# A change to a kernel

A Trainium2 kernel in Tile for eight cores. Each change is traced through the code before it is run; then its result is given, and at the end why.

## The inputs

From the reference program:

~~~python
kernel_name = 'mk_conv_preact_d2_conv_nhwc256_r2_291665'
_drawn_inputs = setup_float32
def setup_float32(seed: int=0):
    np.random.seed(seed)
    _w = jnp.asarray
    def _rec_inputs():
        import jax
        import jax.numpy as jnp
        _gk = jax.random.key(0)
        x = 7.22e-05 + 1 * jax.random.normal(jax.random.fold_in(_gk, 1), (32, 32, 32, 128), jnp.float32)
        return x
    x = _rec_inputs()
    def _L0_conv_setup():
        import jax, jax.numpy as jnp
        import numpy as np
        B, V, H, CIN, S = (32, 32, 32, 128, 128)
        key = jax.random.key(0)
        k1, k2 = jax.random.split(key)
        x = jax.random.normal(k1, (B, V, H, CIN), dtype=jnp.float32)
        accumulators = jax.random.uniform(k2, (V, H, CIN, S), dtype=jnp.float32, minval=0.1, maxval=1.1)
        return {'x': x, 'accumulators': accumulators}
    _L0_conv_all = _L0_conv_setup()
    _L0_conv_in = {k: v for k, v in _L0_conv_all.items() if k in ('accumulators',)}
    del _L0_conv_all
    def _L1_conv_setup():
        import jax, jax.numpy as jnp
        import numpy as np
        NEG_SLOPE = 0.01
        LN_EPS = 1e-05
        L2_EPS = 1e-12
        key = jax.random.key(0)
        ks = jax.random.split(key, 8)
        B, T, N, C = (16, 32, 32, 128)
        local_feat = jax.random.normal(ks[0], (B, T, N, C), dtype=jnp.float32)
        global_feat = jax.random.normal(ks[1], (B, C), dtype=jnp.float32)
        pos = jax.random.normal(ks[2], (B, T * N, 3), dtype=jnp.float32)
        adj_w = jax.random.normal(ks[3], (C, C), dtype=jnp.float32) * (1.0 / np.sqrt(C))
        affine_w = jax.random.normal(ks[4], (C, C), dtype=jnp.float32) * np.sqrt(2.0 / C)
        affine_b = jnp.zeros((C,), dtype=jnp.float32)
        ln_g = jnp.ones((C,), dtype=jnp.float32)
        ln_b = jnp.zeros((C,), dtype=jnp.float32)
        return {'local_feat': local_feat, 'global_feat': global_feat, 'pos': pos, 'adj_w': adj_w, 'affine_w': affine_w, 'affine_b': affine_b, 'ln_g': ln_g, 'ln_b': ln_b}
    _L1_conv_all = _L1_conv_setup()
    _L1_conv_in = {k: v for k, v in _L1_conv_all.items() if k in ('global_feat', 'pos', 'adj_w', 'affine_w', 'affine_b', 'ln_g', 'ln_b')}
    del _L1_conv_all
    return {'x': x, 'L0_conv_accumulators': _L0_conv_in['accumulators'], 'L1_conv_global_feat': _L1_conv_in['global_feat'], 'L1_conv_pos': _L1_conv_in['pos'], 'L1_conv_adj_w': _L1_conv_in['adj_w'], 'L1_conv_affine_w': _L1_conv_in['affine_w'], 'L1_conv_affine_b': _L1_conv_in['affine_b'], 'L1_conv_ln_g': _L1_conv_in['ln_g'], 'L1_conv_ln_b': _L1_conv_in['ln_b']}
def setup_float32(seed=0):
    import zlib
    import numpy as np
    out = dict(_drawn_inputs(seed))
    spreads = {'L1_conv_affine_b': (0.0, 0.1), 'L1_conv_ln_g': (1.0, 0.2), 'L1_conv_ln_b': (0.0, 0.1)}
    factors = {}
    for name, (base, spread) in spreads.items():
        noise = np.random.default_rng([zlib.crc32(name.encode()), seed]).standard_normal(out[name].shape)
        drawn = base * np.exp(spread * noise) if base else spread * noise
        out[name] = jnp.asarray(drawn.astype(out[name].dtype))
    for name, factor in factors.items():
        out[name] = (out[name] * factor).astype(out[name].dtype)
    return out
def setup_inputs():
    return {k: jnp.asarray(v).astype(jnp.bfloat16) for k, v in setup_float32(0).items()}
~~~

## The kernel

This version passes the check below. Parts that the changes do not touch are left out, as marked.

~~~python
import numpy as np
from concourse import mybir
import concourse.bass as bass
from concourse.libnrt import PhysicalAddress
from concourse.replica_groups import get_dma_mask_from_physical, logical_to_physical_core_id
BF = mybir.dt.bfloat16
F = mybir.dt.float32
ALU = mybir.AluOpType
ACT = mybir.ActivationFunctionType
AX = mybir.AxisListType
ENG = mybir.EngineType
G8 = [list(range(8))]
RB = 14.667662567
CB = 2.0 ** -8
LN2 = 0.6931471805599453
def input_shard_spec():
    a = ("core_a", "core_b", "hbm")
    return {
        "x": (None, a, None, None),
        "L0_conv_accumulators": (a, None, None, None),
    }
def kernel(tc, ins, outs):
# ... lines 23 to 30 left out
    with es:
        const = es.enter_context(tc.sbuf_pool(name="const", bufs=1))
        main = es.enter_context(tc.sbuf_pool(name="main", bufs=1))
        work = es.enter_context(tc.sbuf_pool(name="work", bufs=2))
        gpool = es.enter_context(tc.sbuf_pool(name="gpool", bufs=3))
        epool = es.enter_context(tc.sbuf_pool(name="epool", bufs=4))
        xt = main.tile([128, 32, 128], BF, name="xt")
# ... lines 38 to 41 left out
        acc = [main.tile([128, 4, 4, 256], BF, name="acc%d" % i) for i in range(4)]
        W = const.tile([128, 128], BF, name="W")
        Aw = const.tile([128, 128], BF, name="Aw")
        vecs = const.tile([128, 3, 128], BF, name="vecs")
        bcol = const.tile([128, 1], BF, name="bcol")
# ... lines 47 to 51 left out
        def load_acc(i, v):
            return nc.sync.dma_start(out=acc[i][:, v], in_=accv[:, v, 4 * i:4 * i + 4])
        for v in range(4):
            load_acc(0, v)
        def block_ones(t, cols, step_p, step_c, width, val):
            nc.gpsimd.memset(t, val)
            nc.gpsimd.affine_select(out=t, in_=t, compare_op=ALU.is_ge, fill=0.0, base=0,
                                    pattern=[[-step_c, cols]], channel_multiplier=step_p)
            nc.gpsimd.affine_select(out=t, in_=t, compare_op=ALU.is_ge, fill=0.0, base=width - 1,
                                    pattern=[[step_c, cols]], channel_multiplier=-step_p)
        bsel = const.tile([128, 32], BF, name="bsel")
        block_ones(bsel[:], 32, 1, 4, 4, 2.0 ** -12)
        ident = const.tile([128, 128], BF, name="ident")
        nc.gpsimd.memset(ident[:], 0.0)
        nc.gpsimd.affine_select(out=ident[:], in_=ident[:], compare_op=ALU.not_equal, fill=1.0, base=0,
                                pattern=[[-1, 128]], channel_multiplier=1)
        bselT = const.tile([32, 128], F, name="bselT")
        nc.gpsimd.memset(bselT[:], 1.0)
        nc.gpsimd.affine_select(out=bselT[:], in_=bselT[:], compare_op=ALU.is_ge, fill=0.0, base=0,
                                pattern=[[1, 128]], channel_multiplier=-4)
        nc.gpsimd.affine_select(out=bselT[:], in_=bselT[:], compare_op=ALU.is_ge, fill=0.0, base=3,
                                pattern=[[-1, 128]], channel_multiplier=4)
        cen = const.tile([128, 128], BF, name="cen")
        nc.gpsimd.memset(cen[:], -1.0 / 128)
        nc.gpsimd.affine_select(out=cen[:], in_=cen[:], compare_op=ALU.not_equal, fill=127.0 / 128, base=0,
                                pattern=[[-1, 128]], channel_multiplier=1)
        gavg = const.tile([128, 32, 4], F, name="gavg")
        nc.gpsimd.memset(gavg[:], 0.25)
        nc.gpsimd.affine_select(out=gavg[:], in_=gavg[:], compare_op=ALU.is_ge, fill=0.0, base=0,
                                pattern=[[-4, 32], [0, 4]], channel_multiplier=1)
        nc.gpsimd.affine_select(out=gavg[:], in_=gavg[:], compare_op=ALU.is_ge, fill=0.0, base=3,
                                pattern=[[4, 32], [0, 4]], channel_multiplier=-1)
        onesf = const.tile([128, 1], F, name="onesf")
        nc.gpsimd.memset(onesf[:], 1.0)
        ones = const.tile([128, 1], BF, name="ones")
        nc.gpsimd.memset(ones[:], 1.0)
        epsb = const.tile([128, 1], F, name="epsb")
        nc.gpsimd.memset(epsb[:], 1e-5)
        rnb = const.tile([128, 1], F, name="rnb")
        rnbx = const.tile([128, 1], F, name="rnbx")
        nc.gpsimd.memset(rnbx[:], RB)
        sb_ = const.tile([128, 1], F, name="sb_")
        nc.gpsimd.memset(sb_[:], -12 * LN2)
        esel = const.tile([128, 32, 64], BF, name="esel")
        nid = const.tile([128, 32], BF, name="nid")
        nc.gpsimd.tensor_scalar(nid[:], ident[:, 0:32], -1.0, None, op0=ALU.mult)
        nc.gpsimd.tensor_copy(esel[:], nid[:].rearrange("p (h o) -> p h o", o=1).broadcast_to([128, 32, 64]))
        e_t = [main.tile([128, 4, 4, 33], BF, name="e%d" % i) for i in range(3)]
        for t in e_t:
            nc.gpsimd.memset(t[:, :, :, 32:33], 1.0)
        rhs2 = const.tile([128, 256], BF, name="rhs2")
        bcB = const.tile([128, 4, 128], BF, name="bcB")
        hs = [main.tile([128, 8, 128], BF, name="hs%d" % i) for i in range(2)]
        cb = const.tile([128, 1], F, name="cb")
        nc.gpsimd.memset(cb[:], CB)
        zt = const.tile([128, 128], BF, name="zt")
        nc.vector.memset(zt[:], 0.0)
        def warm(pool, n, **kw):
            d = pool.tile([128, 512], F, name="warm", **kw)
            for _ in range(n):
                nc.tensor.matmul(d[:], lhsT=zt[:, 0:128], rhs=zt.rearrange("p (o f) -> p o f", o=1).broadcast_to([128, 4, 128]), start=True, stop=True, skip_group_check=True)
        mxs = [const.tile([128, 128], BF, name="mx%d" % i) for i in range(2)]
        mTs = [const.tile([128, 128], BF, name="mT%d" % i) for i in range(2)]
        for t in mxs:
            nc.gpsimd.memset(t[:], 0.0)
        MR = [slice(0, 8), slice(8, 32)]
        x2 = main.tile([128, 32, 128], BF, name="x2")
        xs = x2
        def xs_scale(ch, a=0, b=8):
            sl = slice(8 * ch + a, 8 * ch + b)
            nc.vector.tensor_tensor(xs[:, sl, :], xt[:, sl, :], ssx[:, 0:1, :].broadcast_to([128, b - a, 128]), op=ALU.mult)
        def xs_shift(ch, a=0, b=8):
            sl = slice(8 * ch + a, 8 * ch + b)
            nc.vector.tensor_tensor(xs[:, sl, :], xs[:, sl, :], ssx[:, 1:2, :].broadcast_to([128, b - a, 128]), op=ALU.add)
        ps0 = ExitStack()
        ps = ps0.enter_context(tc.psum_pool(name="psL0", bufs=2))
        flag = const.tile([1, 1], mybir.dt.int32, name="flag")
        wr = const.tile([128, 1], F, name="wr")
        def bound():
            sb = [const.tile([128, 128], BF, name="wm%d" % i) for i in range(2)]
            prev = W
            for i in range(3):
                wp = ps.tile([128, 128], F, name="wp%d" % i, tag="pt")
                nc.tensor.matmul(wp[:], lhsT=prev[:], rhs=prev[:], start=True, stop=True)
                if i < 2:
                    nc.vector.tensor_scalar(sb[i][:], wp[:], 1e4, -1e4, op0=ALU.min, op1=ALU.max)
                    prev = sb[i]
            ws = const.tile([128, 128], F, name="ws")
            nc.scalar.activation(ws[:], wp[:], ACT.Square, accum_out=wr[:])
        def bound_flag():
            wt = ps.tile([128, 1], F, name="wt", tag="pt")
            nc.tensor.matmul(wt[:], lhsT=onesf[:].broadcast_to([128, 128]), rhs=wr[:], start=True, stop=True)
            nc.vector.tensor_scalar(flag[:], wt[0:1, :], 2.4 ** 16, None, op0=ALU.is_le)
            nc.vector.tensor_scalar(rnb[:], wt[:], 2.4 ** 16, RB + 40.0, op0=ALU.is_le, op1=ALU.mult)
            nc.vector.tensor_scalar(rnb[:], rnb[:], -40.0, None, op0=ALU.add)
        def weights():
            wc = ps.tile([128, 2, 512], F, name="wc", tag="pt")
            nc.tensor.matmul(wc[:, 0, 0:128], lhsT=Aw[:], rhs=cen[:], start=True, stop=True)
            nc.tensor.matmul(wc[:, 1, 0:128], lhsT=bcol[:].broadcast_to([128, 128]), rhs=cen[:], start=True, stop=True)
            nc.scalar.copy(rhs2[:, 0:128], wc[:, 0, 0:128])
            nc.scalar.activation(bcB[:, 0, :], wc[:, 1, 0:128], ACT.Identity, bias=cb[:])
            for i in range(1, 4):
                nc.gpsimd.tensor_copy(bcB[:, i, :], bcB[:, 0, :])
            nc.gpsimd.tensor_copy(rhs2[:, 128:256], W[:])
        with tc.manual_schedule(engines={ENG.PE, ENG.DVE}):
            warm(ps, 6, tag="yp")
            s1 = ps.tile([32, 2, 128], F, name="s1", tag="R")
            s2 = ps.tile([32, 2, 128], F, name="s2", tag="R")
            xm = main.tile([128, 32, 32], BF, name="xm")
# ... lines 161 to 171 left out
            for k in range(2):
                xk = xt[:, 16 * k:16 * k + 16, :].rearrange("p h (g i) -> p (h g) i", i=4)
                xmk = xm1[:, 16 * k:16 * k + 16].rearrange("p h g i -> p (h g) i")
                nc.vector.tensor_tensor(xmk, xk[:, :, 0:2], xk[:, :, 2:4], op=ALU.max)
            st = const.tile([32, 64], F, name="st")
            nc.vector.tensor_reduce(st[:, 0:32], s1[:, 0].rearrange("b (g i) -> b g i", i=4), axis=AX.X, op=ALU.add)
            nc.vector.tensor_reduce(st[:, 32:64], s2[:, 0].rearrange("b (g i) -> b g i", i=4), axis=AX.X, op=ALU.add)
            weights()
            bound()
            warm(ps, 8, tag="yp")
            sg = const.tile([32, 8, 64], F, name="sg")
# ... lines 183 to 185 left out
            def xm_(k):
                xmk = xm1[:, 16 * k:16 * k + 16].rearrange("p h g i -> p (h g) i")
                nc.vector.tensor_tensor(xm[:, 16 * k:16 * k + 16].rearrange("p h g -> p (h g)"), xmk[:, :, 0], xmk[:, :, 1], op=ALU.max)
            mv = const.tile([32, 64], F, name="mv")
            red = nc.vector.tensor_reduce(mv[:], sg.rearrange("b r f -> b f r"), axis=AX.X, op=ALU.add)
            ss = const.tile([32, 64], F, name="ss")
            tmp = const.tile([32, 32], F, name="tmp")
            nc.vector.tensor_tensor(tmp[:], mv[:, 0:32], mv[:, 0:32], op=ALU.mult)
            nc.vector.tensor_tensor(tmp[:], mv[:, 32:64], tmp[:], op=ALU.subtract)
            nc.vector.tensor_scalar(tmp[:], tmp[:], 0.0, 1e-5, op0=ALU.max, op1=ALU.add)
            nc.scalar.activation(tmp[:], tmp[:], ACT.Ln)
            nc.scalar.activation(ss[:, 0:32], tmp[:], ACT.Exp, scale=-0.5)
            xm_(0)
            nc.vector.scalar_tensor_tensor(ss[:, 32:64], mv[:, 0:32], -1.0, ss[:, 0:32], op0=ALU.mult, op1=ALU.mult)
            sse = ps.tile([128, 64], F, name="sse", tag="yp")
            nc.tensor.matmul(sse[:], lhsT=bselT[:], rhs=ss[:], start=True, stop=True)
            xm_(1)
            for k in range(4, 16):
                d = load_acc(k // 4, k % 4)
                tc.add_manual_dep(d.ins, red.ins.name, mybir.DependencyInfo(mybir.DependencyClass.Sync, mybir.DependencyReason.DATA))
            warm(ps, 4, tag="pt")
            ssc = const.tile([128, 2, 32], BF, name="ssc")
            nc.vector.tensor_copy(ssc[:], sse.rearrange("p (t g) -> p t g", t=2))
            ssx = const.tile([128, 2, 128], BF, name="ssx")
            nc.vector.tensor_copy(ssx.rearrange("p t (g i) -> p (t g) i", i=4),
                                  ssc.rearrange("p t (g i) -> p (t g) i", i=1).broadcast_to([128, 64, 4]))
            def m_part(i):
                x_ = xm[:, MR[i], :]
                n = MR[i].stop - MR[i].start
                nc.vector.tensor_tensor(x_, x_, ssc[:, 0:1, :].broadcast_to([128, n, 32]), op=ALU.mult)
                nc.vector.tensor_tensor(x_, x_, ssc[:, 1:2, :].broadcast_to([128, n, 32]), op=ALU.add)
                nc.vector.tensor_reduce(mxs[i][:, MR[i]], x_, axis=AX.X, op=ALU.max)
                mtp = ps.tile([128, 128], BF, name="mtp%d" % i, tag="R")
                nc.tensor.transpose(mtp[:], mxs[i][:], ident[:])
                return mtp
# ... lines 221 to 225 left out
        Y = main.tile([128, 4, 8, 128], BF, name="Y")
        x1 = [main.tile([128, 8, 128], BF, name="x1_%d" % i) for i in range(4)]
        bst = main.tile([128, 4, 4, 6], F, name="bst")
        def bn(b, ch):
            nc.vector.bn_stats(bst[:, b, ch, :], Y[:, ch].rearrange("p r (b f) -> p r b f", b=4)[:, :, b, :])
        with tc.collective(replica_groups=G8, shared_outs=[Y[:]], sems=4) as cc, ps0:
            def l0_exp(u):
                ch, u2 = divmod(u, 2)
                et = e_t[u % 3]
                yp = ps.tile([128, 2, 2, 128], F, name="yp")
                for q in range(2):
                    h0 = 4 * u + 2 * q
                    nc.tensor.matmul(yp[:, q], lhsT=esel[:, h0:h0 + 2, :].rearrange("p h k -> p (h k)"), rhs=mTs[min(ch, 1)].rearrange("p (o f) -> p o f", o=1).broadcast_to([128, 2, 128]),
                                     start=(q == 0), stop=False, skip_group_check=True)
                    for j in range(2):
                        nc.tensor.matmul(yp[:, q, j], lhsT=xs[:, h0:h0 + 2, :].rearrange("p h (k j) -> p j (h k)", j=2)[:, j],
                                         rhs=ident[:], start=False, stop=True, skip_group_check=True)
                nc.scalar.activation(et.rearrange("p a v b -> p a b v")[:, :, 0:32, :],
                                     yp.rearrange("p q j (b v) -> p (q j) b v", v=4), ACT.Exp)
            def l0_out(u):
                ch, u2 = divmod(u, 2)
                et = e_t[u % 3]
                pt = ps.tile([128, 2, 512], F, name="pt")
# ... lines 249 to 257 left out
                R = ps.tile([128, 4, 128], F, name="R")
# ... lines 259 to 262 left out
                L = work.tile([128, 4, 4, 33], F, name="L")
                nc.scalar.activation(L.rearrange("p (q a) v b -> p a q (v b)", a=2), pt[:, :, 0:264].rearrange("p a (q f) -> p a q f", q=2), ACT.Ln)
                T = work.tile([128, 4, 4, 32], F, name="T")
                (nc.vector if u >= 6 else nc.gpsimd).tensor_tensor(T.rearrange("p h v b -> p (h v) b"), L.rearrange("p h v b -> p (h v) b")[:, :, 0:32],
                                        L.rearrange("p h v b -> p (h v) b")[:, :, 32:33].broadcast_to([128, 16, 32]), op=ALU.subtract)
                xo = x1[ch].rearrange("p s (b v j) -> p j v (s b)", b=4, v=4)[:, 4 * u2:4 * u2 + 4]
                nc.vector.tensor_tensor(xo, T[:], R.rearrange("p h (b v) -> p h v b", v=4), op=ALU.add)
                if u2 == 1:
                    inc = cc.remote_dma_broadcast_einops(Y[:, ch], x1[ch][:], remote_sem=cc.sems[ch], rearrange="R P S F -> S P R F")
                    incs.append(inc)
            incs = []
            def arrived(ch):
                cc.wait_inc(cc.sems[ch], incs[ch], acquire=[Y[:, ch]])
# ... lines 276 to 305 left out
                bn(0, 2)
                bn(1, 2)
                for b in (2, 3):
                    bn(b, 1)
                bn(2, 2)
                arrived(3)
                bn(0, 3)
        gat = [main.tile([128, 8, 512], BF, name="gat%d" % i) for i in range(8)]
        obs = [main.tile([128, 4, 128], BF, name="ob%d" % i) for i in range(8)]
        gm = const.tile([128, 4, 4], F, name="gm")
        m2 = const.tile([128, 4, 2], F, name="m2")
        bag = const.tile([128, 4, 2], F, name="bag")
        nmr = const.tile([128, 4], F, name="nmr")
        with tc.collective(replica_groups=G8, shared_outs=[t[:] for t in gat], sems=10) as cc, \
                tc.psum_pool(name="psS", bufs=3, reuse_waits="tile") as psS, \
                tc.psum_pool(name="psU", bufs=2, reuse_waits="tile") as psU, \
                tc.psum_pool(name="psM", bufs=3, reuse_waits="tile") as psM:
            def gn_a(b0, b1):
                n = b1 - b0
                for b in range(b0, b1):
                    nc.vector.bn_aggr(bag[:, b], bst[:, b])
                a = slice(b0, b1)
                if n == 1:
                    nc.vector.scalar_tensor_tensor(bag[:, b0, 1:2], bag[:, b0, 0:1], bag[:, b0, 0:1], bag[:, b0, 1:2], op0=ALU.mult, op1=ALU.add)
                else:
                    nc.vector.tensor_tensor(m2[:, a, 0], bag[:, a, 0], bag[:, a, 0], op=ALU.mult)
                    nc.vector.tensor_tensor(bag[:, a, 1], m2[:, a, 0], bag[:, a, 1], op=ALU.add)
            def gn_b(b0, b1):
                n = b1 - b0
                a = slice(b0, b1)
                gp = psM.tile([128, n, 2], F, name="gp", tag="misc")
                nc.tensor.matmul(gp.rearrange("p b t -> p (b t)"), lhsT=gavg.rearrange("p a b -> p (a b)"),
                                 rhs=bag[:, a, :].rearrange("p b t -> p (b t)"), start=True, stop=True)
                return gp
            def gn_d(b0, b1, gp):
                n = b1 - b0
                a = slice(b0, b1)
                nc.vector.tensor_copy(gm[:, a, 0:2], gp[:])
                if n == 1:
                    nc.vector.scalar_tensor_tensor(gm[:, a, 2], gm[:, a, 0], gm[:, b0, 0:1], gm[:, a, 1], op0=ALU.mult, op1=ALU.subtract)
                else:
                    nc.vector.tensor_tensor(gm[:, a, 2], gm[:, a, 0], gm[:, a, 0], op=ALU.mult)
                    nc.vector.tensor_tensor(gm[:, a, 2], gm[:, a, 2], gm[:, a, 1], op=ALU.subtract)
                nc.vector.tensor_scalar(gm[:, a, 2], gm[:, a, 2], 0.0, -1.0, op0=ALU.min, op1=ALU.mult)
                nc.scalar.activation(gm[:, a, 3], gm[:, a, 2], ACT.Ln, bias=epsb[:])
                nc.scalar.activation(gm[:, a, 3], gm[:, a, 3], ACT.Exp, scale=-0.5)
            def gn_c(b0, b1):
                a = slice(b0, b1)
                nc.vector.scalar_tensor_tensor(nmr[:, a], gm[:, a, 0], -1.0, gm[:, a, 3], op0=ALU.mult, op1=ALU.mult)
            st_ = [dict() for _ in range(4)]
            def pro_g(b):
                g = gpool.tile([128, 4, 8, 32], BF, name="g")
                nc.vector.tensor_scalar(g[:], Y.rearrange("p a r (b f) -> p a r b f", b=4)[:, :, :, b, :],
                                        gm[:, b, 3:4], nmr[:, b:b + 1], op0=ALU.mult, op1=ALU.add)
                gf = g.rearrange("p a r f -> p (a r f)")
                g2 = work.tile([128, 1024], BF, name="g2")
# ... lines 362 to 364 left out
                else:
                    nc.vector.tensor_tensor(g2[:, 0:512], gf[:, 0:512], gf[:, 0:512], op=ALU.mult)
                    nc.gpsimd.tensor_tensor(g2[:, 512:1024], gf[:, 512:1024], gf[:, 512:1024], op=ALU.mult)
                q = work.tile([128, 8, 128], BF, name="q")
                qn = work.tile([128, 8, 128], BF, name="qn")
                st_[b].update(gf=gf, g2=g2, q=q, qn=qn, qf=qn.rearrange("d i f -> d (i f)").rearrange("d (ch rv j) -> d j rv ch", ch=4, j=8))
            def pro_x(b):
                xc = main.tile([128, 1024], BF, name="xc%d" % b)
                for ch in range(4):
                    nc.gpsimd.tensor_copy(xc.rearrange("p (r v ch j) -> p ch r v j", ch=4, v=4, j=8)[:, ch],
                                          Y[:, ch].rearrange("p r (b v j) -> p r b v j", b=4, v=4)[:, :, b])
                st_[b].update(xc=xc)
            def pro_nq(b):
                nq = psM.tile([128, 8], F, name="nq", tag="misc")
                g2 = st_[b]["g2"]
                for i in range(8):
                    nc.tensor.matmul(nq[:, i:i + 1], lhsT=g2[:, 128 * i:128 * i + 128], rhs=ones[:], start=True, stop=True, skip_group_check=True)
                st_[b].update(nq=nq)
            def pro_rn(b):
                rn = work.tile([128, 8], F, name="rn")
                rnh = const.tile([128, 8], BF, name="rnh") if b == 0 else None
                nc.vector.tensor_scalar(rn[:], st_[b]["nq"][:], 1e-24, None, op0=ALU.max)
                nc.scalar.activation(rn[:], rn[:], ACT.Ln, scale=2.0 ** 40)
                if b == 0:
                    nc.scalar.activation(rnh[:], rn[:], ACT.Exp, scale=-0.5, bias=rnb[:])
                nc.scalar.activation(rn[:], rn[:], ACT.Exp, scale=-0.5, bias=rnb[:])
                st_[b].update(rn=rn, rnh=rnh)
            def pro_n(b):
                pro_nq(b)
                pro_rn(b)
            def h_mm(b, a, t):
                gf = st_[b]["gf"]
                for k in range(4):
                    i = 4 * a + k
                    nc.tensor.matmul(t[:, k], lhsT=gf[:, 128 * i:128 * i + 128], rhs=rhs2[:, 0:128], start=True, stop=True, skip_group_check=True)
            def h_evac(b, a, t):
                nc.vector.tensor_tensor(hs[b % 2][:, 4 * a:4 * a + 4, 0:128], t, bcB[:], op=ALU.add)
            def pro_h(b, a):
                t = psM.tile([128, 4, 128], F, name="hp", tag="misc")
                h_mm(b, a, t)
                h_evac(b, a, t[:])
            def pro_qm(b, a):
                t = psM.tile([128, 4, 128], F, name="qp", tag="misc")
                gf = st_[b]["gf"]
                for k in range(4):
                    i = 4 * a + k
                    nc.tensor.matmul(t[:, k], lhsT=gf[:, 128 * i:128 * i + 128], rhs=W[:], start=True, stop=True, skip_group_check=True)
                nc.vector.tensor_tensor(st_[b]["q"][:, 4 * a:4 * a + 4, :], t[:],
                                        st_[b]["rn"][:, 4 * a:4 * a + 4].rearrange("p (i o) -> p i o", o=1).broadcast_to([128, 4, 128]), op=ALU.mult)
            def pro_q(b):
                qT = psM.tile([128, 8, 128], BF, name="qT", tag="misc")
                for i in range(8):
                    nc.tensor.transpose(qT[:, i], st_[b]["q"][:, i], ident[:])
                nc.vector.tensor_copy(st_[b]["qn"][:], qT[:])
            def pro_first():
                b = 0
                s0 = st_[0]
                ht = [psU.tile([128, 4, 128], F, name="ht%d" % a, tag="u") for a in range(2)]
                q0 = [psS.tile([128, 512], F, name="q%d" % a, tag="S") for a in range(2)]
                def q_mm(a):
                    nc.tensor.matmul(q0[a][:], lhsT=W[:], rhs=s0["gf"][:, 512 * a:512 * a + 512], start=True, stop=True)
                    nc.scalar.copy(s0["q"].rearrange("p i f -> p (i f)")[:, 512 * a:512 * a + 512], q0[a][:])
# ... lines 427 to 436 left out
                gn_a(1, 4)
                gp = gn_b(1, 4)
                h_evac(b, 1, ht[1][:])
                warm(psS, 2, tag="S")
                rB = psM.tile([128, 8, 128], BF, name="rB", tag="misc")
                for i in range(8):
                    nc.tensor.transpose(rB[:, i], s0["rnh"][:, i:i + 1].broadcast_to([128, 128]), ident[:])
                warm(psS, 3, tag="S")
                gn_d(1, 4, gp)
                for a in range(2):
                    h = slice(4 * a, 4 * a + 4)
# ... lines 448 to 450 left out
            def core_s(k):
                un, i = divmod(k, 8)
                b, hf = divmod(un, 2)
                S = psS.tile([128, 512], F, name="S")
                nc.tensor.matmul(S[:], lhsT=st_[b]["gf"][:, 128 * i:128 * i + 128], rhs=st_[b]["qf"][:, 4 * hf:4 * hf + 4], start=True, stop=True)
                E = epool.tile([128, 512], BF, name="E")
                nc.scalar.activation(E[:], S[:], ACT.Exp, scale=st_[b]["rn"][:, i:i + 1])
                Es[k] = E
            def core_av(k):
                un, i = divmod(k, 8)
                if i == 0:
                    us[un] = psU.tile([128, 4, 128], F, name="u")
                u, E = us[un], Es.pop(k)
                for jj in range(4):
                    nc.tensor.matmul(u[:, jj], lhsT=E[:, 128 * jj:128 * jj + 128], rhs=hs[(un // 2) % 2][:, i, :],
                                     start=(i == 0 and jj == 0), stop=(i == 7), skip_group_check=True)
            ts_ = {}
            def post_a(un):
                u = us.pop(un)
                sm = work.tile([128, 2, 4], F, name="sm")
                ust = work.tile([128, 4, 6], F, name="ust")
                uag = work.tile([128, 4, 2], F, name="uag")
                for jj in range(4):
                    nc.vector.bn_stats(ust[:, jj], u[:, jj])
                for jj in range(4):
                    nc.vector.bn_aggr(uag[:, jj], ust[:, jj])
                nc.vector.scalar_tensor_tensor(sm[:, 0], uag[:, :, 0], 1e-5 / CB ** 2, uag[:, :, 0], op0=ALU.mult, op1=ALU.mult)
                nc.vector.tensor_tensor(sm[:, 0], uag[:, :, 1], sm[:, 0], op=ALU.add)
                nc.scalar.activation(sm[:, 1], sm[:, 0], ACT.Ln, scale=2.0 ** -24)
                nc.scalar.activation(sm[:, 1], sm[:, 1], ACT.Exp, scale=-0.5, bias=sb_[:])
                ts_[un] = (u, uag, sm)
            def post_t(un):
                u, uag, sm = ts_[un]
                t = work.tile([128, 4, 128], BF, name="t")
                if un < 5:
                    nc.vector.tensor_tensor(sm[:, 0], uag[:, :, 0], sm[:, 1], op=ALU.mult)
                    nc.vector.tensor_tensor(t[:], u[:], sm[:, 1].rearrange("p (c o) -> p c o", o=1).broadcast_to([128, 4, 128]), op=ALU.mult)
                    nc.gpsimd.tensor_tensor(t[:], t[:], sm[:, 0].rearrange("p (c o) -> p c o", o=1).broadcast_to([128, 4, 128]), op=ALU.subtract)
                else:
                    for jj in range(4):
                        nc.vector.tensor_scalar(t[:, jj], u[:, jj], uag[:, jj, 0:1], sm[:, 1, jj:jj + 1], op0=ALU.subtract, op1=ALU.mult)
                eng = nc.vector if un >= 6 else nc.gpsimd
                eng.tensor_tensor(t[:], t[:], vecs[:, 1:2, :].broadcast_to([128, 4, 128]), op=ALU.mult)
                eng.tensor_tensor(t[:], t[:], vecs[:, 2:3, :].broadcast_to([128, 4, 128]), op=ALU.add)
                ts_[un] = t
            def post_b(un):
                b, hf = divmod(un, 2)
                t = ts_.pop(un)
                t2 = work.tile([128, 4, 128], BF, name="t2")
                nc.vector.scalar_tensor_tensor(t2[:], t[:], 0.01, t[:], op0=ALU.mult, op1=ALU.max)
                ym = psM.tile([128, 4, 128], BF, name="ym", tag="misc")
                for jj in range(4):
                    nc.tensor.transpose(ym[:, jj], st_[b]["xc"].rearrange("p (t j) -> p j t", j=8)[:, 4 * hf + jj], ident[:])
                nc.vector.tensor_tensor(obs[un][:], t2[:], ym[:], op=ALU.add)
            def send(un, cols=(0, 512), sems=None, groups=((1, 2, 3, 4, 5, 6, 7),)):
                b, hf = divmod(un, 2)
                c0, c1 = cols
# ... lines 508 to 529 left out
            def pre_last():
                ym = psM.tile([128, 4, 128], BF, name="ym", tag="misc")
                for jj in range(4):
                    nc.tensor.transpose(ym[:, jj], st_[3]["xc"].rearrange("p (t j) -> p j t", j=8)[:, 4 + jj], ident[:])
                ts_["ym"] = ym
            def post_last():
# ... lines 536 to 538 left out
                sm = work.tile([128, 2, 4], F, name="sm")
                ust = work.tile([128, 4, 6], F, name="ust")
                uag = work.tile([128, 4, 2], F, name="uag")
                for a in range(2):
                    h = slice(2 * a, 2 * a + 2)
                    for jj in (2 * a, 2 * a + 1):
                        nc.vector.bn_stats(ust[:, jj], u[:, jj])
                    for jj in (2 * a, 2 * a + 1):
                        nc.vector.bn_aggr(uag[:, jj], ust[:, jj])
                    nc.vector.scalar_tensor_tensor(sm[:, 0, h], uag[:, h, 0], 1e-5 / CB ** 2, uag[:, h, 0], op0=ALU.mult, op1=ALU.mult)
                    nc.vector.tensor_tensor(sm[:, 0, h], uag[:, h, 1], sm[:, 0, h], op=ALU.add)
                    nc.scalar.activation(sm[:, 1, h], sm[:, 0, h], ACT.Ln, scale=2.0 ** -24)
                    nc.scalar.activation(sm[:, 1, h], sm[:, 1, h], ACT.Exp, scale=-0.5, bias=sb_[:])
                tl = []
                for a in range(2):
                    h = slice(2 * a, 2 * a + 2)
                    t = work.tile([128, 2, 128], BF, name="tl")
                    nc.vector.scalar_tensor_tensor(sm[:, 0, h], uag[:, h, 0], -1.0, sm[:, 1, h], op0=ALU.mult, op1=ALU.mult)
                    for c in range(2):
                        jj = 2 * a + c
                        nc.scalar.activation(t[:, c], u[:, jj], ACT.Identity, scale=sm[:, 1, jj:jj + 1], bias=sm[:, 0, jj:jj + 1])
                    tl.append(t)
                for a in range(2):
                    h = slice(2 * a, 2 * a + 2)
                    t = tl[a]
                    nc.vector.tensor_tensor(t[:], t[:], vecs[:, 1:2, :].broadcast_to([128, 2, 128]), op=ALU.mult)
                    nc.vector.tensor_tensor(t[:], t[:], vecs[:, 2:3, :].broadcast_to([128, 2, 128]), op=ALU.add)
                    t2 = work.tile([128, 2, 128], BF, name="tl2")
                    nc.vector.scalar_tensor_tensor(t2[:], t[:], 0.01, t[:], op0=ALU.mult, op1=ALU.max)
                    nc.vector.tensor_tensor(obs[un][:, h], t2[:], ym[:, h], op=ALU.add)
                    if a == 0:
                        send(7, (0, 256), [7])
# ... lines 571 to 573 left out
            def at(k, f, *a):
                inj.append((k, f, a))
# ... lines 576 to 597 left out
            with tc.manual_schedule(engines={ENG.PE, ENG.DVE, ENG.Pool}):
                gn_a(0, 1)
                gp = gn_b(0, 1)
                bn(1, 3)
                gn_d(0, 1, gp)
                warm(psS, 9, tag="S")
                bn(2, 3)
# ... lines 605 to 624 left out
        with tc.If(safe < 1):
# ... lines 626 to 629 left out
            t1, t2 = (scr[2][:, 2048 + 128 * i:2048 + 128 * i + 128] for i in range(2))
            mine = scr[3]
            gs = const.tile([128, 2], F, name="gs")
            rn = const.tile([128, 8], F, name="rnx")
            sm = const.tile([128, 12], F, name="smx")
            hst = hs[0]
            with tc.psum_pool(name="psX", bufs=1) as ps:
                with tc.For_i(0, 4) as bi:
                    nc.vector.tensor_copy(yb.rearrange("p (a r f) -> p a r f", a=4, r=8), Y[:, :, :, bass.ds(bi * 32, 32)])
                    nc.vector.tensor_copy(gs[:, 0:1], gm.rearrange("p b f -> p (b f)")[:, bass.ds(bi * 4 + 3, 1)])
                    nc.vector.tensor_copy(gs[:, 1:2], nmr[:, bass.ds(bi, 1)])
                    nc.vector.tensor_scalar(g, yb, gs[:, 0:1], gs[:, 1:2], op0=ALU.mult, op1=ALU.add)
                    nc.vector.tensor_tensor(g2, g, g, op=ALU.mult)
                    pa = ps.tile([128, 512], F, name="pa")
                    for i in range(8):
                        nc.tensor.matmul(pa[:, i:i + 1], lhsT=g2[:, 128 * i:128 * i + 128], rhs=ones[:], start=True, stop=True, skip_group_check=True)
                    nc.vector.tensor_scalar(rn[:], pa[:, 0:8], 1e-24, None, op0=ALU.max)
                    nc.scalar.activation(rn[:], rn[:], ACT.Ln, scale=2.0 ** 40)
                    nc.scalar.activation(rn[:], rn[:], ACT.Exp, scale=-0.5, bias=rnbx[:])
                    pt = ps.tile([128, 8, 128], BF, name="ptx")
                    for i in range(8):
                        nc.tensor.transpose(pt[:, i], g[:, 128 * i:128 * i + 128], ident[:])
                    nc.vector.tensor_tensor(ntok.rearrange("p (i f) -> p i f", i=8), pt[:],
                                            rn.rearrange("p (i o) -> p i o", o=1).broadcast_to([128, 8, 128]), op=ALU.mult)
                    for i in range(8):
                        nc.tensor.transpose(pt[:, i], ntok[:, 128 * i:128 * i + 128], ident[:])
# ... lines 656 to 661 left out
                    for a in range(2):
                        for k in range(4):
                            nc.tensor.matmul(pa[:, 128 * k:128 * k + 128], lhsT=g[:, 512 * a + 128 * k:512 * a + 128 * k + 128], rhs=rhs2[:, 0:128],
                                             start=True, stop=True, skip_group_check=True)
                        nc.vector.tensor_tensor(hst[:, 4 * a:4 * a + 4, 0:128], pa.rearrange("p (k f) -> p k f", k=4), bcB[:], op=ALU.add)
                    S = ps.tile([128, 1024], F, name="Sx")
                    u = ps.tile([128, 128], F, name="ux")
                    xT = ps.tile([128, 128], BF, name="xTx")
                    for j in range(8):
                        for a in range(2):
                            nc.tensor.matmul(S[:, 512 * a:512 * a + 512], lhsT=qn[:, 128 * j:128 * j + 128], rhs=nfT[:, 512 * a:512 * a + 512], start=True, stop=True)
                        nc.vector.tensor_reduce(sm[:, 0:1], S[:], axis=AX.X, op=ALU.max)
                        nc.vector.tensor_scalar(sm[:, 0:1], sm[:, 0:1], -1.0, None, op0=ALU.mult)
                        nc.scalar.activation(En, S[:], ACT.Exp, bias=sm[:, 0:1])
                        for i in range(8):
                            nc.tensor.transpose(pt[:, i], En[:, 128 * i:128 * i + 128], ident[:])
# ... lines 678 to 680 left out
                        nc.tensor.transpose(xT[:], xcp[:, 128 * j:128 * j + 128], ident[:])
                        nc.vector.bn_stats(sm[:, 2:8], u[:])
                        nc.vector.bn_aggr(sm[:, 8:10], sm[:, 2:8])
                        nc.scalar.activation(sm[:, 1:2], sm[:, 8:9], ACT.Square, scale=1e-5 ** 0.5 / CB)
                        nc.vector.tensor_tensor(sm[:, 1:2], sm[:, 1:2], sm[:, 9:10], op=ALU.add)
                        nc.scalar.activation(sm[:, 1:2], sm[:, 1:2], ACT.Ln, scale=2.0 ** -24)
                        nc.scalar.activation(sm[:, 1:2], sm[:, 1:2], ACT.Exp, scale=-0.5, bias=sb_[:])
                        nc.vector.tensor_scalar(t1, u[:], sm[:, 8:9], sm[:, 1:2], op0=ALU.subtract, op1=ALU.mult)
                        nc.vector.tensor_tensor(t1, t1, vecs[:, 1, :], op=ALU.mult)
                        nc.vector.tensor_tensor(t1, t1, vecs[:, 2, :], op=ALU.add)
                        nc.vector.scalar_tensor_tensor(t2, t1, 0.01, t1, op0=ALU.mult, op1=ALU.max)
                        nc.vector.tensor_tensor(ob[:, 128 * j:128 * j + 128], t2, xT[:], op=ALU.add)
# ... lines 693 to 713 left out
~~~

## The check

Each version is built for the chip and then run in the instruction-level simulator with its race detector on. The run must end, and the outputs must be finite and agree with the reference within bounds. A version can fail by a data race, a semaphore race, a deadlock, NaN or inf, wrong values, a read of memory that it has not written, or a refusal by the build. The simulator fills memory that was never written with NaN and refuses most reads of bytes that still belong to an earlier tile. Tile gives a tile its slot at its first write; tiles of one tag take their slots in the order in which the code first writes them, while other ready work may be reordered; a deadlock over slots is found when the kernel is built. The race detector takes semaphore waits and drains, with what follows from them, as order. Queue order serves between TensorE's matmuls and transposes, except in the row-tile case below; on another engine it does not order a compute instruction's write after an earlier compute instruction's read, whatever the distance. It also counts as data races, when nothing orders them, two engines on one PSUM bank and 32-partition quadrant, reads included; two matmuls from different row tiles of one tiling mode into one bank and quadrant; and two Pool instructions in which different Q7 cores both read or both write the same 16 partitions, the cores being counted from each operand's start partition. A wait on an engine's compute instruction covers its earlier compute instructions. Most reads of SBUF or PSUM bytes last written under another tensor's name are refused, padding included.

## Change 1, to the kernel above

~~~diff
--- before.py
+++ after.py
@@ -142,8 +142,7 @@
             wt = ps.tile([128, 1], F, name="wt", tag="pt")
             nc.tensor.matmul(wt[:], lhsT=onesf[:].broadcast_to([128, 128]), rhs=wr[:], start=True, stop=True)
             nc.vector.tensor_scalar(flag[:], wt[0:1, :], 2.4 ** 16, None, op0=ALU.is_le)
-            nc.vector.tensor_scalar(rnb[:], wt[:], 2.4 ** 16, RB + 40.0, op0=ALU.is_le, op1=ALU.mult)
-            nc.vector.tensor_scalar(rnb[:], rnb[:], -40.0, None, op0=ALU.add)
+            nc.vector.tensor_scalar(rnb[:], wt[:], 2.4 ** 16, 5.0 ** 0.5, op0=ALU.is_le, op1=ALU.mult)
         def weights():
             wc = ps.tile([128, 2, 512], F, name="wc", tag="pt")
             nc.tensor.matmul(wc[:, 0, 0:128], lhsT=Aw[:], rhs=cen[:], start=True, stop=True)
@@ -193,8 +192,7 @@
             nc.vector.tensor_tensor(tmp[:], mv[:, 0:32], mv[:, 0:32], op=ALU.mult)
             nc.vector.tensor_tensor(tmp[:], mv[:, 32:64], tmp[:], op=ALU.subtract)
             nc.vector.tensor_scalar(tmp[:], tmp[:], 0.0, 1e-5, op0=ALU.max, op1=ALU.add)
-            nc.scalar.activation(tmp[:], tmp[:], ACT.Ln)
-            nc.scalar.activation(ss[:, 0:32], tmp[:], ACT.Exp, scale=-0.5)
+            nc.gpsimd.tensor_scalar(ss[:, 0:32], tmp[:], -0.5, None, op0=ALU.pow)
             xm_(0)
             nc.vector.scalar_tensor_tensor(ss[:, 32:64], mv[:, 0:32], -1.0, ss[:, 0:32], op0=ALU.mult, op1=ALU.mult)
             sse = ps.tile([128, 64], F, name="sse", tag="yp")
@@ -347,8 +345,7 @@
                     nc.vector.tensor_tensor(gm[:, a, 2], gm[:, a, 0], gm[:, a, 0], op=ALU.mult)
                     nc.vector.tensor_tensor(gm[:, a, 2], gm[:, a, 2], gm[:, a, 1], op=ALU.subtract)
                 nc.vector.tensor_scalar(gm[:, a, 2], gm[:, a, 2], 0.0, -1.0, op0=ALU.min, op1=ALU.mult)
-                nc.scalar.activation(gm[:, a, 3], gm[:, a, 2], ACT.Ln, bias=epsb[:])
-                nc.scalar.activation(gm[:, a, 3], gm[:, a, 3], ACT.Exp, scale=-0.5)
+                nc.gpsimd.tensor_scalar(gm[:, a, 3], gm[:, a, 2], 1e-5, -0.5, op0=ALU.add, op1=ALU.pow)
             def gn_c(b0, b1):
                 a = slice(b0, b1)
                 nc.vector.scalar_tensor_tensor(nmr[:, a], gm[:, a, 0], -1.0, gm[:, a, 3], op0=ALU.mult, op1=ALU.mult)
@@ -384,10 +381,9 @@
                 rn = work.tile([128, 8], F, name="rn")
                 rnh = const.tile([128, 8], BF, name="rnh") if b == 0 else None
                 nc.vector.tensor_scalar(rn[:], st_[b]["nq"][:], 1e-24, None, op0=ALU.max)
-                nc.scalar.activation(rn[:], rn[:], ACT.Ln, scale=2.0 ** 40)
                 if b == 0:
-                    nc.scalar.activation(rnh[:], rn[:], ACT.Exp, scale=-0.5, bias=rnb[:])
-                nc.scalar.activation(rn[:], rn[:], ACT.Exp, scale=-0.5, bias=rnb[:])
+                    nc.gpsimd.tensor_scalar(rnh[:], rn[:], -0.5, rnb[:], op0=ALU.pow, op1=ALU.mult)
+                nc.gpsimd.tensor_scalar(rn[:], rn[:], -0.5, rnb[:], op0=ALU.pow, op1=ALU.mult)
                 st_[b].update(rn=rn, rnh=rnh)
             def pro_n(b):
                 pro_nq(b)
@@ -476,8 +472,7 @@
                     nc.vector.bn_aggr(uag[:, jj], ust[:, jj])
                 nc.vector.scalar_tensor_tensor(sm[:, 0], uag[:, :, 0], 1e-5 / CB ** 2, uag[:, :, 0], op0=ALU.mult, op1=ALU.mult)
                 nc.vector.tensor_tensor(sm[:, 0], uag[:, :, 1], sm[:, 0], op=ALU.add)
-                nc.scalar.activation(sm[:, 1], sm[:, 0], ACT.Ln, scale=2.0 ** -24)
-                nc.scalar.activation(sm[:, 1], sm[:, 1], ACT.Exp, scale=-0.5, bias=sb_[:])
+                nc.gpsimd.tensor_scalar(sm[:, 1], sm[:, 0], -0.5, None, op0=ALU.pow)
                 ts_[un] = (u, uag, sm)
             def post_t(un):
                 u, uag, sm = ts_[un]
@@ -547,8 +542,7 @@
                         nc.vector.bn_aggr(uag[:, jj], ust[:, jj])
                     nc.vector.scalar_tensor_tensor(sm[:, 0, h], uag[:, h, 0], 1e-5 / CB ** 2, uag[:, h, 0], op0=ALU.mult, op1=ALU.mult)
                     nc.vector.tensor_tensor(sm[:, 0, h], uag[:, h, 1], sm[:, 0, h], op=ALU.add)
-                    nc.scalar.activation(sm[:, 1, h], sm[:, 0, h], ACT.Ln, scale=2.0 ** -24)
-                    nc.scalar.activation(sm[:, 1, h], sm[:, 1, h], ACT.Exp, scale=-0.5, bias=sb_[:])
+                    nc.gpsimd.tensor_scalar(sm[:, 1, h], sm[:, 0, h], -0.5, None, op0=ALU.pow)
                 tl = []
                 for a in range(2):
                     h = slice(2 * a, 2 * a + 2)
~~~

### Trace

1. The diff, hunk by hunk.
- `bound_flag`: `rnb` becomes `(wt <= 2.4**16) * 5.0**0.5` in one Vector instruction. The add of -40 goes. `rnb` is [128,1] fp32 in SBUF.
- L0 statistics: the ScalarE Ln and Exp on `tmp` [32,32] become one Pool `pow` into `ss[:, 0:32]`.
- `gn_d`: Ln with bias `epsb`, then Exp, become one Pool add and pow, `gm[:, a, 2]` into `gm[:, a, 3]`.
- `pro_rn`: Ln and one or two Exp become Pool `pow` then `mult` by `rnb[:]`, into `rnh` (bf16, b=0) and into `rn` in place.
- `post_a`: Ln and Exp become Pool `pow`, `sm[:, 0]` into `sm[:, 1]`.
- `post_last`: the same on `sm[:, 0, h]` into `sm[:, 1, h]`, for two halves. No tile, tag, PSUM bank or explicit semaphore is added.

2. `rnb` and `pro_rn` are one formula, so their values are checked together. Before: `exp(-0.5*ln(nq*2^40) + RB)` = nq^-0.5 · 2^-20 · exp(14.667662567). Since 20·0.6931471806 = 13.862943611, the rest is 0.804718956, which is ln(5)/2. So the old scale is sqrt(5)·nq^-0.5. After: `pow(-0.5)` then `mult` by sqrt(5). These agree.
When the bound fails, the old scale has bias -40, nearly zero; the new factor is exactly 0. Can that give NaN? `rn` is first clamped by `nc.vector.tensor_scalar(rn[:], ..., 1e-24, None, op0=ALU.max)`, so pow gives at most 1e12, and 1e12·0 is 0. Then `E = exp(S*0)` is 1 and finite. The `tc.If(safe < 1)` path uses `rnbx`, which remains `RB` with its own Ln and Exp, and does not read the altered `rnb`. No mixture of log form and linear form remains among the printed readers of `rnb`.

3. L0 pow. The line before is `nc.vector.tensor_scalar(tmp[:], tmp[:], 0.0, 1e-5, op0=ALU.max, op1=ALU.add)`, so the base is at least 1e-5 and the result at most 316. exp(-0.5 ln v) equals v^-0.5. Shapes: [32,32] into columns 0:32 of `ss` [32,64]. The next reader is Vector `scalar_tensor_tensor(ss[:, 32:64], ..., ss[:, 0:32], ...)`, a cross-engine dependency on a Tile tile, for which Tile generates the wait. The matmul into `sse` reads all 64 columns; both producers are in front of it in the code.

4. Can the Pool step block this section? Here `manual_schedule(engines={ENG.PE, ENG.DVE})` fixes PE and Vector but not Pool. Earlier printed Pool work is constants, plus in `weights()` copies of `bcB` and `W`; the `bcB` copies depend on a ScalarE evacuation of `wc`, which comes from a PE matmul placed before the `red` reduction. None of the printed Pool work needs `ss`, `sse` or anything downstream, so Vector waiting on Pool closes no cycle.

5. `gn_d` values. For n=1, `gm[:, a, 2]` is mean·mean - E[y²], the negative variance; for n=3 the two tensor_tensor lines give the same. Then `0.0, -1.0, op0=ALU.min, op1=ALU.mult` gives a value at or above 0. The new line gives (var + 1e-5)^-0.5, which is what Ln with `bias=epsb` and Exp at -0.5 gave; `epsb` holds 1e-5. Negative base: excluded by the min. Indices: `a = slice(0,1)` gives [128,1], `slice(1,4)` gives [128,3] at stride 4; input and output agree.

6. `gn_d` order. This part runs under `manual_schedule(engines={ENG.PE, ENG.DVE, ENG.Pool})`, so Pool goes in code order. Pool's pow needs the Vector line just above it; `gn_c` and `pro_g` on Vector need `gm[..., 3]` after it in the code. Each printed dependency points backward in code order, so in-order Pool adds no cycle. `gn_d(1, 4, gp)` writes entries 1 to 3, disjoint from the entry 0 that `pro_g(0)` reads. `pro_first` and `pro_g` are partly left out; the printed part shows no later producer that this pow needs.

7. `pro_rn` on Pool with b=0: `rnh` reads `rn`, then the second instruction overwrites `rn` in place. Is there a race between the Pool pair? Both operate on 128 partitions starting at 0, so core k serves 16k to 16k+15 in each, and no two different cores touch one 16-partition group. The write after read is on one tile, tracked by Tile as RAW/WAR/WAW history. The Trainium skill's GPSIMD page warns only of a later Pool instruction reading partitions that a different core wrote; the start partitions here rule that out. The first read of `rn` follows a Vector write from PSUM `nq`, so Pool itself touches no PSUM.

8. Pool operand legality. All inputs and outputs are SBUF tiles: `tmp`, `ss`, `gm`, `rn`, `rnh`, `rnb`, `sm`. `u` and `nq` in PSUM are still read by Vector. The pointer scalar `rnb[:]` is [128,1] fp32, matching 128 partitions, with the other scalar an immediate. Output dtype bf16 for `rnh` is a plain conversion; `nid` is already a bf16 result of Pool `tensor_scalar`. Whether `ALU.pow` is legal on Pool is a fact that the Trainium skill does not state; it leaves a small residual risk rather than a finding.

9. `rnb` initialisation. Its sole printed writer is now one Vector instruction covering all [128,1], in `bound_flag`, whose call is in a left-out part. The old ScalarE Exp read the same tile at the same code point, so the Vector write precedes the Pool read in the trace if it preceded that one. No partial write is introduced: the removed second line was in place.

10. `post_a` values. Old: exp(-0.5·ln(s·2^-24) - 12 ln2) = s^-0.5·2^12·2^-12 = s^-0.5. New: s^-0.5. Base zero? `sm[:, 0]` is var + (1e-5/CB²)·mean². `rhs2` and `bcB` are centred and `bcB` carries an added `CB`, so the mean of `u` is about CB times a sum of exponentials, making s about 1e-5·(sum E)² or more. It is positive. The size that the 2^-24 guarded against was for Ln; a direct fp32 pow needs no such scaling.

11. `post_a` and `post_t` hazards, trips un=0, 3 and 7. Vector writes `sm[:, 0]`, Pool writes `sm[:, 1]`, then for un<5 Vector overwrites `sm[:, 0]` with `uag*sm[:, 1]`. That write follows Pool's read, and also truly depends on Pool's result. For un=5 and 6, Vector reads `sm[:, 1, jj:jj+1]` as pointer scalars, again after Pool. `sm` has two work slots; reuse two units later waits on the readers of the earlier tile, all earlier in code. un=7 goes through `post_last`: columns 0:2 then 2:4, the Pool writes being disjoint; ScalarE's Identity reads scale `sm[:, 1, jj:jj+1]` after them and bias after Vector's rewrite. The start of `post_last` is left out but the statistics are shown whole.

12. Weighing. Every formula matches its old one, bases are positive, and each moved engine access is on tiles whose dependencies Tile orders. The riskiest new access is the in-place Pool `rn` with pointer `rnb`; it closes on Tile's tracking of the write after read on one tile, on identical start partitions and on `op0=ALU.max` with 1e-24 before it. The remaining risk is acceptance of pow on Pool with mixed scalars. The forecast is a pass.

Verdict before the run: it passes the check (chance of passing: 85 in 100).

### Result

The version was refused by the build.

~~~text
AssertionError: tensor_scalar on nc.gpsimd: op0=pow and op1=bypass must each be one of bypass, add, subtract, mult, max, min, is_equal, is_gt, is_ge, is_le, is_lt, the Pool engine's TENSOR_SCALAR op set (neuron-cc: NCC_IXCG966 "Instruction engine check failed (Pool)"; a bit-vector op pair is a Vector-engine-only form there, NCC_IBIR766). not_equal and the bit-vector ops run on nc.vector.tensor_scalar; divide, pow, mod and abs_max on neither engine's tensor_scalar
~~~

## Why change 1 failed

Another version passed the same check. Against the failing version (the hunks that bear on the fault; 2 others are left out):

~~~diff
--- before.py
+++ after.py
@@ -83,6 +83,10 @@
                                 pattern=[[4, 32], [0, 4]], channel_multiplier=-1)
         onesf = const.tile([128, 1], F, name="onesf")
         nc.gpsimd.memset(onesf[:], 1.0)
+        mhalf = const.tile([128, 1], F, name="mhalf")
+        nc.gpsimd.memset(mhalf[:], -0.5)
+        def rsqrt(out, x):
+            nc.gpsimd.tensor_tensor(out, x, mhalf[0:x.shape[0], :].broadcast_to(list(x.shape)), op=ALU.pow)
         ones = const.tile([128, 1], BF, name="ones")
         nc.gpsimd.memset(ones[:], 1.0)
         epsb = const.tile([128, 1], F, name="epsb")
@@ -142,7 +146,8 @@
             wt = ps.tile([128, 1], F, name="wt", tag="pt")
             nc.tensor.matmul(wt[:], lhsT=onesf[:].broadcast_to([128, 128]), rhs=wr[:], start=True, stop=True)
             nc.vector.tensor_scalar(flag[:], wt[0:1, :], 2.4 ** 16, None, op0=ALU.is_le)
-            nc.vector.tensor_scalar(rnb[:], wt[:], 2.4 ** 16, 5.0 ** 0.5, op0=ALU.is_le, op1=ALU.mult)
+            nc.vector.tensor_scalar(rnb[:], wt[:], 2.4 ** 16, -1e30, op0=ALU.is_le, op1=ALU.mult)
+            nc.vector.tensor_scalar(rnb[:], rnb[:], 1e30, 0.2, op0=ALU.add, op1=ALU.max)
         def weights():
             wc = ps.tile([128, 2, 512], F, name="wc", tag="pt")
             nc.tensor.matmul(wc[:, 0, 0:128], lhsT=Aw[:], rhs=cen[:], start=True, stop=True)
@@ -192,7 +197,7 @@
             nc.vector.tensor_tensor(tmp[:], mv[:, 0:32], mv[:, 0:32], op=ALU.mult)
             nc.vector.tensor_tensor(tmp[:], mv[:, 32:64], tmp[:], op=ALU.subtract)
             nc.vector.tensor_scalar(tmp[:], tmp[:], 0.0, 1e-5, op0=ALU.max, op1=ALU.add)
-            nc.gpsimd.tensor_scalar(ss[:, 0:32], tmp[:], -0.5, None, op0=ALU.pow)
+            rsqrt(ss[:, 0:32], tmp[:])
             xm_(0)
             nc.vector.scalar_tensor_tensor(ss[:, 32:64], mv[:, 0:32], -1.0, ss[:, 0:32], op0=ALU.mult, op1=ALU.mult)
             sse = ps.tile([128, 64], F, name="sse", tag="yp")
@@ -340,12 +345,14 @@
                 a = slice(b0, b1)
                 nc.vector.tensor_copy(gm[:, a, 0:2], gp[:])
                 if n == 1:
-                    nc.vector.scalar_tensor_tensor(gm[:, a, 2], gm[:, a, 0], gm[:, b0, 0:1], gm[:, a, 1], op0=ALU.mult, op1=ALU.subtract)
+                    nc.vector.tensor_scalar(gm[:, a, 4], gp[:, :, 0], -1.0, None, op0=ALU.mult)
+                if n == 1:
+                    nc.vector.scalar_tensor_tensor(gm[:, a, 2], gm[:, a, 0], gm[:, b0, 4:5], gm[:, a, 1], op0=ALU.mult, op1=ALU.add)
                 else:
                     nc.vector.tensor_tensor(gm[:, a, 2], gm[:, a, 0], gm[:, a, 0], op=ALU.mult)
-                    nc.vector.tensor_tensor(gm[:, a, 2], gm[:, a, 2], gm[:, a, 1], op=ALU.subtract)
-                nc.vector.tensor_scalar(gm[:, a, 2], gm[:, a, 2], 0.0, -1.0, op0=ALU.min, op1=ALU.mult)
-                nc.gpsimd.tensor_scalar(gm[:, a, 3], gm[:, a, 2], 1e-5, -0.5, op0=ALU.add, op1=ALU.pow)
+                    nc.vector.tensor_tensor(gm[:, a, 2], gm[:, a, 1], gm[:, a, 2], op=ALU.subtract)
+                nc.vector.tensor_scalar(gm[:, a, 2], gm[:, a, 2], 0.0, 1e-5, op0=ALU.max, op1=ALU.add)
+                rsqrt(gm[:, a, 3], gm[:, a, 2])
             def gn_c(b0, b1):
                 a = slice(b0, b1)
                 nc.vector.scalar_tensor_tensor(nmr[:, a], gm[:, a, 0], -1.0, gm[:, a, 3], op0=ALU.mult, op1=ALU.mult)
@@ -380,10 +387,11 @@
             def pro_rn(b):
                 rn = work.tile([128, 8], F, name="rn")
                 rnh = const.tile([128, 8], BF, name="rnh") if b == 0 else None
-                nc.vector.tensor_scalar(rn[:], st_[b]["nq"][:], 1e-24, None, op0=ALU.max)
+                n2 = work.tile([128, 8], F, name="n2")
+                nc.vector.tensor_scalar(n2[:], st_[b]["nq"][:], 1e-24, rnb[:], op0=ALU.max, op1=ALU.mult)
                 if b == 0:
-                    nc.gpsimd.tensor_scalar(rnh[:], rn[:], -0.5, rnb[:], op0=ALU.pow, op1=ALU.mult)
-                nc.gpsimd.tensor_scalar(rn[:], rn[:], -0.5, rnb[:], op0=ALU.pow, op1=ALU.mult)
+                    rsqrt(rnh[:], n2[:])
+                rsqrt(rn[:], n2[:])
                 st_[b].update(rn=rn, rnh=rnh)
             def pro_n(b):
                 pro_nq(b)
@@ -472,7 +480,7 @@
                     nc.vector.bn_aggr(uag[:, jj], ust[:, jj])
                 nc.vector.scalar_tensor_tensor(sm[:, 0], uag[:, :, 0], 1e-5 / CB ** 2, uag[:, :, 0], op0=ALU.mult, op1=ALU.mult)
                 nc.vector.tensor_tensor(sm[:, 0], uag[:, :, 1], sm[:, 0], op=ALU.add)
-                nc.gpsimd.tensor_scalar(sm[:, 1], sm[:, 0], -0.5, None, op0=ALU.pow)
+                rsqrt(sm[:, 1], sm[:, 0])
                 ts_[un] = (u, uag, sm)
             def post_t(un):
                 u, uag, sm = ts_[un]
@@ -542,7 +550,7 @@
                         nc.vector.bn_aggr(uag[:, jj], ust[:, jj])
                     nc.vector.scalar_tensor_tensor(sm[:, 0, h], uag[:, h, 0], 1e-5 / CB ** 2, uag[:, h, 0], op0=ALU.mult, op1=ALU.mult)
                     nc.vector.tensor_tensor(sm[:, 0, h], uag[:, h, 1], sm[:, 0, h], op=ALU.add)
-                    nc.gpsimd.tensor_scalar(sm[:, 1, h], sm[:, 0, h], -0.5, None, op0=ALU.pow)
+                    rsqrt(sm[:, 1, h], sm[:, 0, h])
                 tl = []
                 for a in range(2):
                     h = slice(2 * a, 2 * a + 2)
~~~

The message reports `tensor_scalar on nc.gpsimd: op0=pow and op1=bypass`. The deciding rule comes from the message: both ops must lie in the Pool engine's TENSOR_SCALAR set, and `pow` is on neither engine's `tensor_scalar`.

Three calls have exactly that pair: `nc.gpsimd.tensor_scalar(ss[:, 0:32], tmp[:], -0.5, None, op0=ALU.pow)`, and the ones in `post_a` and `post_last`. The first is likely the one refused, being earliest in the printed code; the message names no line. The call in `gn_d` (`op0=ALU.add, op1=ALU.pow`) and the two in `pro_rn` (`op0=ALU.pow, op1=ALU.mult`) break the same rule. Operands and values play no part.

The repair puts `op=ALU.pow` into `rsqrt`, a Pool `tensor_tensor` against `mhalf`, filled with -0.5, and replaces every `tensor_scalar` `pow`. That form has one op, so the companion steps move to Vector: `gn_d` adds 1e-5 there, and `pro_rn` multiplies by `rnb` before the power, with 0.2 in place of `5.0 ** 0.5`, since 0.2^-0.5 is sqrt(5). This cures the refusal by using an instruction form the build accepts.

On a chip. The build refuses this version, so no program exists and nothing reaches a chip.

The trace in hindsight. Step 8 went wrong. It put the right question, then let it go: "Whether `ALU.pow` is legal on Pool is a fact that the Trainium skill does not state; it leaves a small residual risk rather than a finding." Legal operands were in effect taken to carry a legal op. Step 12 narrowed the doubt to "pow on Pool with mixed scalars", yet the refused pair is plain `pow` with bypass.

The printed code could have raised the weight of the doubt: in the kernel before the change no printed instruction uses `ALU.pow`, each inverse root is an Ln and an Exp on ScalarE, and the printed Pool `tensor_scalar` for `nid` uses only `ALU.mult`. One unsupported op shared by all six new calls deserved far more than a residual. The code does not state the op set itself; that needs the engine's rule.

The arithmetic of steps 2, 5 and 10 recounts correctly, but no run tested it, since the build stopped first.

To carry over. When a change moves arithmetic to another engine's `tensor_scalar`, check each op, the second slot included, against that engine's op set for that instruction form; legal memory, shape and dtype do not establish it. Here `pow` is refused in `tensor_scalar` on Pool and accepted by the build in its `tensor_tensor`.
